# A change to a kernel

A Trainium2 kernel in raw Bass. Each change is traced through the code before it is run; then its result is given, and at the end why.

## The inputs

From the reference program:

~~~python
kernel_name = 'mk_prb_d1_jaxref_r8_2a11e2'
_drawn_inputs = setup_inputs
def setup_inputs(seed: int=0):
    np.random.seed(seed)
    _w = jnp.asarray
    def _L0_attn_setup():
        import jax, jax.numpy as jnp
        import numpy as np
        NUM_HEADS = 16
        def _rope_tables(seq_len, head_dim, dtype):
            pos = jnp.arange(seq_len, dtype=jnp.float32)
            inv = jnp.power(10000.0, -2.0 * jnp.arange(head_dim // 2, dtype=jnp.float32) / head_dim)
            ang = pos[:, None] * inv[None, :]
            cos = jnp.repeat(jnp.cos(ang), 2, axis=-1).astype(dtype)
            sin = jnp.repeat(jnp.sin(ang), 2, axis=-1).astype(dtype)
            return (cos[None, None], sin[None, None])
        def _rotate_half_interleaved(x):
            x2 = jnp.stack([-x[..., 1::2], x[..., ::2]], axis=-1)
            return x2.reshape(x.shape)
        key = jax.random.key(seed)
        k0, k1, k2, k3 = jax.random.split(key, 4)
        B, N, C = (2, 256, 128)
        s = 1.0 / np.sqrt(C)
        return {'x': jax.random.normal(k0, (B, N, C), dtype=jnp.float32), 'Wq': jax.random.normal(k1, (C, C), dtype=jnp.float32) * s, 'Wk': jax.random.normal(k2, (C, C), dtype=jnp.float32) * s, 'Wv': jax.random.normal(k3, (C, C), dtype=jnp.float32) * s}
    _L0_attn_in = _L0_attn_setup()
    def _L0_ffn_setup():
        import jax, jax.numpy as jnp
        import numpy as np
        B, S, E, H, NE, TOP_K = (4, 256, 128, 256, 8, 2)
        key = jax.random.key(seed)
        ks = jax.random.split(key, 5)
        s = 0.02
        return {'x': jax.random.normal(ks[0], (B, S, E), jnp.float32), 'w1': jax.random.normal(ks[1], (NE, E, H), jnp.float32) * s, 'b1': jnp.zeros((NE, H), jnp.float32), 'w2': jax.random.normal(ks[2], (NE, H, H), jnp.float32) * s, 'b2': jnp.zeros((NE, H), jnp.float32), 'w3': jax.random.normal(ks[3], (NE, H, E), jnp.float32) * s, 'b3': jnp.zeros((NE, E), jnp.float32), 'gate_w': jax.random.normal(ks[4], (E, NE), jnp.float32) * s, 'gate_b': jnp.zeros((NE,), jnp.float32)}
    _L0_ffn_in = _L0_ffn_setup()
    _d = {'L0_attn_x': _L0_attn_in['x'], 'L0_attn_Wq': _L0_attn_in['Wq'], 'L0_attn_Wk': _L0_attn_in['Wk'], 'L0_attn_Wv': _L0_attn_in['Wv'], 'L0_ffn_w1': _L0_ffn_in['w1'], 'L0_ffn_b1': _L0_ffn_in['b1'], 'L0_ffn_w2': _L0_ffn_in['w2'], 'L0_ffn_b2': _L0_ffn_in['b2'], 'L0_ffn_w3': _L0_ffn_in['w3'], 'L0_ffn_b3': _L0_ffn_in['b3'], 'L0_ffn_gate_w': _L0_ffn_in['gate_w'], 'L0_ffn_gate_b': _L0_ffn_in['gate_b']}
    _x0 = _d['L0_attn_x']
    _d['L0_attn_x'] = jax.random.normal(jax.random.fold_in(jax.random.key(seed), 1), (4, 1024, 128), dtype=_x0.dtype)
    del _x0
    return _d
def setup_inputs(seed=0):
    import zlib
    import numpy as np
    out = dict(_drawn_inputs(seed))
    spreads = {'L0_ffn_b1': (0.0, 0.8),
     'L0_ffn_b2': (0.0, 0.8),
     'L0_ffn_b3': (0.0, 0.333),
     'L0_ffn_gate_b': (0.0, 0.47)}
    factors = {'L0_ffn_w1': 8.0, 'L0_ffn_w2': 8.0, 'L0_ffn_w3': 8.0, 'L0_ffn_gate_w': 2.893}
    for name, (base, spread) in spreads.items():
        noise = np.random.default_rng([zlib.crc32(name.encode()), seed]).standard_normal(out[name].shape)
        drawn = base * np.exp(spread * noise) if base else spread * noise
        out[name] = jnp.asarray(drawn.astype(out[name].dtype))
    for name, factor in factors.items():
        out[name] = (out[name] * factor).astype(out[name].dtype)
    return out
~~~

## The kernel

This version passes the check below. Parts that the changes do not touch are left out, as marked.

~~~python
import concourse.bass as bass
from concourse import mybir
from contextlib import ExitStack
F32 = mybir.dt.float32
F32R = mybir.dt.float32r
I32 = mybir.dt.int32
U32 = mybir.dt.uint32
ACT = mybir.ActivationFunctionType
ALU = mybir.AluOpType
AX = mybir.AxisListType
P = 128
B, N, C = 4, 1024, 128
# ... lines 13 to 15 left out
STEPS = B * G
TILES = B * N // P
BT = N // P
HALF = N // 2
MT = N // P
# ... lines 21 to 30 stand in the diff
CYCLES = (SLOT_TILES - 3) // CYCLE
ZERO_PIECES = -(-UNIT_ROOM // 16)
UNITS = 2 * MT * 2
# ... lines 34 to 41 left out
GROUPED = 2
GATHER = 5
SAFE_SCORE = 60.0
# ... lines 45 to 51 stand in the diff
WARM_LATE = (3, 1)
FIRST_SCATTER = 66
# ... lines 54 to 62 stand in the diff
def block_ending_in(g):
    for mt, h in heads_of(g):
        if h == HG - 1:
# ... lines 66 to 77 left out
def plan_jobs():
# ... lines 79 to 83 left out
    def place(job, n):
# ... lines 85 to 100 left out
    jobs.update((divmod(n, BLOCKS), job) for n, job in turns.items())
# ... lines 102 to 114 left out
def build(nc, x, Wq, Wk, Wv, w1, b1, w2, b2, w3, b3, gw, gb, rope_cos, rope_sin, consts, out):
    ctx = ExitStack()
    with ctx:
        def sb(name, shape, dt=F32):
            return ctx.enter_context(nc.sbuf_tensor(name, shape, dt))
        def sem(name):
            return ctx.enter_context(nc.semaphore(name))
# ... lines 122 to 129 stand in the diff
        attn_all = sb("attn_all", [P, STEPS, BT, HG * D])
        cst = sb("cst", [P, CST])
        ident, before, ones = cst[:, 0:P], cst[:, P:2 * P], cst[:, 2 * P:3 * P]
        prefer = cst[:, 384:392]
# ... lines 134 to 140 stand in the diff
        probs = sb("probs", [P, PROB_RING, HG, HALF])
        o_sb = sb("o_sb", [P, HALF])
        o_rec = sb("o_rec", [P, 4 * HG])
        logits = sb("logits", [P, TILES, E_])
        gates = sb("gates", [P, TILES, 2])
        slot_i = sb("slot_i", [P, 2, TILES], I32)
        expert_i = sb("expert_i", [P, 40], I32)
        gbias = sb("gbias", [P, E_])
        b_raw = sb("b_raw", [4 * E_, P])
        b12 = sb("b12", [P, 2, E_, 2])
        zeros = sb("zeros", [P, HALF // 2])
        w_raw = sb("w_raw", [P, 3 * C])
        wT = sb("wT", [P, 4, C])
# ... lines 154 to 157 left out
        peaks = sb("peaks", [P, B])
# ... lines 159 to 163 left out
        rt = sb("rt", [P, 12, TILES, E_])
        rs = sb("rs", [P, 8, TILES])
        rcmp = sb("rcmp", [P, 40, E_])
        r8 = sb("r8", [P, 12, E_])
# ... lines 168 to 183 left out
        w1_sb = w_st[:, :, 0:HID]
        w2_sb = w_st[:, :, HID:3 * HID].rearrange("p a (k n) -> p a k n", k=2)
        w3_sb = w_st[:, :, 3 * HID:WCOLS].rearrange("p a (k n) -> p a k n", k=2)
        w_all = parts[:].bitcast(F32).rearrange("p g s n -> p (g s n)").rearrange("p (e n) -> p e n", e=E_)
        xs_sb = part(2048, 1024).rearrange("p (q n) -> p q n", q=4)
        xsT = part(3072, 512).rearrange("p (a n) -> p a n", a=2)
        h1, h2 = (part(lo, 1024).rearrange("p (a k n) -> p a k n", a=2, k=2) for lo in (3584, 4608))
        y_sb = part(5632, 512).rearrange("p (a k c) -> p a k c", a=2, k=2)
        b3_sb = part(6144, E_ * C).rearrange("p (e c) -> p e c", e=E_)
        b3_st = part(7168, 2 * C).rearrange("p (a c) -> p a c", a=2)
        b12_st = part(7424, 8).rearrange("p (a l h) -> p a l h", a=2, l=2)
        gath = part(0, 2 * GATHER * C).rearrange("p (k c) -> p k c", c=C)
# ... lines 196 to 208 left out
        y_ps = [bank(6), bank(7)]
        h1_ps, h2_ps = [bank(2), bank(3)], [bank(4), bank(5)]
        names = """x_loaded0 x_loaded0b x_loaded1 x_loaded2 x_loaded3 small_loaded gate_loaded rope_loaded0 rope_loaded1 bias_loaded
# ... lines 212 to 218 stand in the diff
            l1_done l2_done l3_done g1_done g2_done y_made y_stored0 y_stored1
            gathered combined comb_chain out_ready out_stored
            fb_loaded fb_v_loaded fb_scores fb_max fb_shift fb_exp fb_turned fb_copied fb_pv fb_chain fb_normed fb_ready fb_stored""".split()
        S = {n: sem(n) for n in names}
# ... lines 223 to 227 left out
        def _(sp):
# ... lines 229 to 231 left out
            for m in range(2):
                cols = slice(m * HALF, (m + 1) * HALF)
                sp.dma_start(cos_sb[:, cols], rope_cos[:, cols]).then_inc(rope_loaded[m], 16)
                sp.dma_start(sin_sb[:, cols], rope_sin[:, cols]).then_inc(rope_loaded[m], 16)
                if m == 0:
                    for k, bias in enumerate((b1, b2)):
                        sp.dma_start(b_raw[2 * E_ * k:2 * E_ * (k + 1), :], bias.rearrange("e (h p) -> (e h) p", p=P))\
                            .then_inc(S["small_loaded"], 16)
                    sp.dma_start(wvg[:, C:VG], gw).then_inc(S["gate_loaded"], 16)
# ... lines 241 to 259 left out
            def load_half(dst, src, t, half, signal):
                cols = slice(half * HALF, (half + 1) * HALF)
                sp.dma_start(dst[:, cols].bitcast(F32), src[bass.ds(t * P, P), cols]).then_inc(signal, 16)
# ... lines 263 to 271 left out
            def load_expert(e):
                sp.dma_start(w_all[:, e, 0:HID], w1[e]).then_inc(S["w_loaded"], 16)
                sp.dma_start(w_all[:, e, HID:3 * HID].rearrange("p (k n) -> p k n", k=2),
                             w2[e].rearrange("(k p) n -> p k n", p=P)).then_inc(S["w_loaded"], 16)
# ... lines 276 to 288 stand in the diff
                sp.wait_ge(S["aux_read"], AUX[("plain", g, 1)] + 1)
                sp.wait_ge(rot_made[u], g // 2)
# ... lines 291 to 297 left out
            for t in range(SPLIT):
                for j in range(BLOCKS):
# ... lines 300 to 310 left out
                        sp.wait_ge(S["scores_done"], group_units(t) + (KEYS_READ if t >= GROUPED else 3 * UNITS // 4))
                        load_half(k_st, k_d, t + 1, 0, S["ka_loaded"])
# ... lines 313 to 319 stand in the diff
                        store_parts(g)
                    job = JOBS.get((t, j), ("none",))
                    if job[0] == "plain" and job[2]:
                        exchange_rows(job[1])
                    if t * BLOCKS + j == EXPERT_LOADS[0]:
                        for u in range(2):
                            sp.wait_ge(hi_made[u], 2 * B)
                            sp.wait_ge(sq_made[u], 2 * B)
                        sp.dma_start(b3_sb.rearrange("p e c -> p (e c)"),
                                     b3.rearrange("(a e) c -> a (e c)", a=1).partition_broadcast(P)).then_inc(S["bias_loaded"], 16)
                        for k in range(4):
                            sp.wait_ge(parts_stored[k], 16 * B)
# ... lines 332 to 334 left out
                    if (t, j) == (SPLIT - 1, MT + 2):
                        sp.wait_ge(S["aux_read"], AUX[("bound",)] + 1)
                        sp.wait_ge(S["x_scattered"], 16 * 2 * TILES)
# ... lines 338 to 342 left out
            for n in range(2, CYCLE):
# ... lines 344 to 360 left out
            with sp.If(sp.value_load(flag_i[0:1, 0:1], min_val=0, max_val=1)):
# ... lines 362 to 366 left out
                sp.wait_ge(S["out_stored"], 16 * (B + 1))
# ... lines 368 to 370 left out
                sp.wait_ge(S["fb_stored"], 16 * B)
            sp.wait_ge(S["out_stored"], 16 * (B + 1))
        @block.gpsimd
        def _(pool):
            nc.gpsimd.memset(zeros[:], 0.0).then_inc(S["zero_made"], 1)
# ... lines 376 to 379 left out
            def rotate(g):
# ... lines 381 to 385 left out
                nc.gpsimd.tensor_tensor(rot[:, u, :], t_cos[:, u, :], t_sin[:, u, :], ALU.add).then_inc(rot_made[u], 1)
# ... lines 387 to 393 left out
            def square(g):
                u = g % 2
                pool.wait_ge(rot_made[u], g // 2 + 1)
                nc.gpsimd.tensor_tensor(square_of(g), rot[:, u, :], rot[:, u, :], ALU.mult).then_inc(sq_made[u], 1)
# ... lines 398 to 413 left out
            def scatter(i):
                for c in range(2):
                    nc.gpsimd.indirect_dma_start(
                        out=slots_x_d, out_offset=bass.IndirectOffsetOnAxis(ap=slot_i[:, c, i:i + 1].bitcast(U32), axis=0),
                        in_=xn_all[:, i, :], in_offset=None).then_inc(S["x_scattered"], 16)
            starts = plan_scatter()
            assert max(starts) <= (SPLIT - 1) * BLOCKS + MT + 2
            for t in range(SPLIT):
                for j in range(BLOCKS):
                    i = starts.get(t * BLOCKS + j)
                    if i is not None:
                        if i == 0:
                            pool.wait_ge(S["x_zeroed"], 16 * ZERO_PIECES)
                            pool.wait_ge(S["routed"], 1)
# ... lines 428 to 436 stand in the diff
            with pool.Fori(0, CYCLES) as i:
                for n in range(CYCLE):
                    store_y(i, n)
            store_y(CYCLES, 0)
            pool.wait_ge(y_stored[0], 16 * ((SLOT_TILES + 1) // 2))
            pool.wait_ge(y_stored[1], 16 * (SLOT_TILES // 2))
            for i in range(STEPS - SPLIT):
                if i >= 1:
                    pool.wait_ge(S["combined"], i)
                for k in range(min(GATHER, TILES - GATHER * i)):
                    block_done((SPLIT + i) * BLOCKS + 3 * k)
                    for c in range(2):
                        nc.gpsimd.indirect_dma_start(
                            out=gath[:, GATHER * c + k, :], out_offset=None, in_=slots_y_d,
                            in_offset=bass.IndirectOffsetOnAxis(ap=slot_i[:, c, GATHER * i + k:GATHER * i + k + 1].bitcast(U32), axis=0))\
                            .then_inc(S["gathered"], 16)
        @block.scalar
        def _(act):
            for k, w in enumerate((Wq, Wk, Wv)):
                act.dma_start(w_raw[:, k * C:(k + 1) * C], w).then_inc(S["small_loaded"], 16)
            act.dma_start(cst[:], consts).then_inc(S["small_loaded"], 16)
            act.wait_ge(S["stats_made"], 1)
            nc.scalar.activation(std[:, 0, 0:BT], std[:, 1, 0:BT], ACT.Sqrt).then_inc(S["std_made"], 1)
            act.wait_ge(S["zero_made"], 1)
# ... lines 461 to 467 left out
            nc.scalar.activation(wvg[:, 0:C], o_ps[:, 2 * C:3 * C], ACT.Copy).then_inc(S["wT_copied"], 1)
# ... lines 469 to 480 left out
            nc.scalar.activation(b12[:].rearrange("p l e h -> p (l e h)"), o_ps[:, 3 * C:3 * C + 4 * E_], ACT.Copy).then_inc(S["wT_copied"], 1)
# ... lines 482 to 504 left out
            def group_exps(t, phase, first=False):
                for g in range(GROUPS):
                    if isinstance(t, int) and (t, g) == ROUTE_EXP:
                        act.wait_ge(S["max_made"], 1)
                        nc.scalar.activation(rt[:, 1], rt[:, 0], ACT.Exp).then_inc(S["exp_made"], 1)
# ... lines 510 to 520 left out
                                         group_slot(g)[:, 0:size * HALF].rearrange("p (h n) -> p h n", n=HALF),
                                         ACT.Exp, scale=SCALE).then_inc(S["exp_done"], 1)
            group_exps(GROUPED, 0)
# ... lines 524 to 531 stand in the diff
                        ins = nc.scalar.activation(dst[:, par, k, rows], src[k][:, rows], ACT.Gelu, bias=b12_st[:, par, n, k:k + 1])
                    ins.then_inc(S[signal], 1)
            gelus(0, -2)
            gelus(0, -1)
            with act.Fori(0, CYCLES) as i:
                for n in range(CYCLE):
                    gelus(i, n)
            gelus(CYCLES, 0)
            nc.scalar.activation(fb[:, 3:4], zeros[:, 0:1], ACT.Exp)
# ... lines 541 to 552 left out
        def _(dve):
            dve.sem_inc(S["y_made"], 2)
            links = {}
            def link(ins, chain="dve_chain"):
                links[chain] = links.get(chain, 0) + 1
                ins.then_inc(S[chain], 1)
                dve.wait_ge(S[chain], links[chain])
            def statistics(lo, hi):
# ... lines 561 to 574 left out
                nc.vector.tensor_scalar(std[:, 1, t], std[:, 0, t], EPS, None, ALU.add).then_inc(S["stats_made"], 1)
# ... lines 576 to 601 left out
            def turn_parts(g):
# ... lines 603 to 611 left out
                nc.vector.tensor_tensor(t_sin[:, u, :], proj_ps[u][:, HALF:N], sin_sb[:, cols], ALU.mult).then_inc(S["proj_read"], 1)
            def rotate_first_queries():
                dve.wait_ge(S["proj_read"], 2)
                nc.vector.tensor_tensor(rot[:, 1, :], t_cos[:, 1, :], t_sin[:, 1, :], ALU.add).then_inc(rot_made[1], 1)
# ... lines 616 to 639 left out
            def peak(b):
                dve.wait_ge(S["aux_done"], AUX[("norm", b)] + 1)
                nc.vector.tensor_reduce(peaks[:, b:b + 1], aux_ps, AX.X, ALU.max).then_inc(S["aux_read"], 1)
# ... lines 643 to 649 left out
            def copy_rows(b, half):
                dve.wait_ge(S["aux_done"], AUX[("rows", b, half)] + 1)
# ... lines 652 to 659 left out
            def plain_part(g, part):
# ... lines 661 to 670 left out
                nc.vector.scalar_tensor_tensor(rot[:, u, lo:lo + HALF // 2], aux_ps[:, 0:HALF // 2], -1.0, sin_sb[:, cols],
                                               ALU.mult, ALU.mult).then_inc(S["aux_read"], 1)
            def join_parts(g, stage):
                u = g % 2
                if stage == 0:
                    dve.wait_ge(exchanged[u], 32 * (g // 2 - 1))
                    nc.vector.tensor_tensor(rot[:, u, :], t_cos[:, u, :], t_sin[:, u, :], ALU.add).then_inc(rot_made[u], 1)
# ... lines 678 to 684 left out
                else:
                    dve.wait_ge(S["aux_done"], AUX[("norm", g // 4 - 1)] + 1)
                    nc.vector.tensor_tensor(square_of(g), rot[:, u, :], rot[:, u, :], ALU.mult).then_inc(sq_made[u], 1)
# ... lines 688 to 690 left out
            def normalise(t, half):
# ... lines 692 to 695 left out
                nc.vector.tensor_tensor(attn_all[:, bass.ds(t, 1), 4 * half:4 * half + 4, :].rearrange("p a k (h d) -> p (a k h) d", d=D),
                                        o[:, :, 0:D], o_rec[:].rearrange("p (a b) -> p a b", b=1).to_broadcast([P, 4 * HG, D]),
                                        ALU.mult).then_inc(S["aux_read"], 1)
                dve.wait_ge(S["aux_read"], aux_of_turn(t, half) + 1)
            def per_tile(a):
                return a.rearrange("p (k a) -> p k a", a=1).to_broadcast([P, TILES, E_])
            def route(n):
                prefer_b = prefer.rearrange("p (a e) -> p a e", a=1).to_broadcast([P, TILES, E_])
# ... lines 704 to 713 stand in the diff
                    dve.wait_ge(S["aux_read"], AUX[("values", B - 1, BT // 2 - 1)] + 1)
                    link(nc.vector.tensor_reduce(rs[:, 0], logits[:], AX.X, ALU.max))
                    nc.vector.tensor_tensor(rt[:, 0], logits[:], per_tile(rs[:, 0]), ALU.subtract).then_inc(S["max_made"], 1)
                elif n == 1:
                    dve.wait_ge(S["exp_made"], 1)
                    link(nc.vector.tensor_reduce(rs[:, 1], rt[:, 1], AX.X, ALU.add))
                    link(nc.vector.reciprocal(rs[:, 2], rs[:, 1]))
                elif n == 2:
                    link(nc.vector.tensor_tensor(rt[:, 2], rt[:, 1], per_tile(rs[:, 2]), ALU.mult))
                    link(nc.vector.tensor_reduce(gates[:, :, 0], rt[:, 2], AX.X, ALU.max))
                elif n == 3:
                    link(nc.vector.tensor_tensor(rt[:, 6], rt[:, 2], per_tile(gates[:, :, 0]), ALU.is_equal))
                    link(nc.vector.tensor_tensor(rt[:, 7], rt[:, 6], prefer_b, ALU.mult))
                elif n == 4:
                    link(nc.vector.tensor_reduce(rs[:, 3], rt[:, 7], AX.X, ALU.max))
                    link(nc.vector.tensor_tensor(rt[:, 4], rt[:, 7], per_tile(rs[:, 3]), ALU.is_equal))
                elif n == 5:
                    link(nc.vector.scalar_tensor_tensor(rt[:, 3], rt[:, 4], -2.0, rt[:, 2], ALU.mult, ALU.add))
                    link(nc.vector.tensor_reduce(gates[:, :, 1], rt[:, 3], AX.X, ALU.max))
                elif n == 6:
                    link(nc.vector.tensor_tensor(rt[:, 6], rt[:, 3], per_tile(gates[:, :, 1]), ALU.is_equal))
                    link(nc.vector.tensor_tensor(rt[:, 7], rt[:, 6], prefer_b, ALU.mult))
                elif n == 7:
                    link(nc.vector.tensor_reduce(rs[:, 3], rt[:, 7], AX.X, ALU.max))
                    link(nc.vector.tensor_tensor(rt[:, 5], rt[:, 7], per_tile(rs[:, 3]), ALU.is_equal))
                elif n == 8:
                    nc.vector.tensor_tensor(rt[:, 8], rt[:, 4], rt[:, 5], ALU.add).then_inc(S["masks_made"], 1)
                    nc.vector.memset(rt[:, 7], 1.0)
                    link(nc.vector.memset(rcmp[:], 1.0))
                elif n == 9:
                    dve.wait_ge(S["aux_read"], AUX[("count",)] + 1)
                    for e in range(E_ // 2):
                        ins = nc.vector.tensor_tensor_scan(rt[:, 10, :, e], rt[:, 7, :, e], rt[:, 9, :, e], 0.0, ALU.mult, ALU.add)
                    link(ins)
                elif n == 10:
                    for e in range(E_ // 2, E_):
                        ins = nc.vector.tensor_tensor_scan(rt[:, 10, :, e], rt[:, 7, :, e], rt[:, 9, :, e], 0.0, ALU.mult, ALU.add)
                    link(ins)
                elif n == 11:
                    link(nc.vector.tensor_tensor(rt[:, 6], count_b, fill_b, ALU.is_gt))
                    nc.vector.tensor_reduce(pairs, rt[:, 6, 1::2, :].rearrange("p k e -> p e k"), AX.X, ALU.add)
                    link(nc.vector.tensor_reduce(r8[:, 1], rt[:, 6, 0::2, :].rearrange("p k e -> p e k"), AX.X, ALU.add))
                elif n == 12:
                    nc.vector.tensor_tensor_scan(pairs_to, rcmp[:, 0, :], pairs, 0.0, ALU.mult, ALU.add)
                    link(nc.vector.tensor_tensor(odd, r8[:, 1], pairs, ALU.subtract))
                    link(nc.vector.tensor_tensor_scan(odd_to, rcmp[:, 0, :], odd, 0.0, ALU.mult, ALU.add))
                elif n == 13:
# ... lines 761 to 768 stand in the diff
                elif n == 15:
                    link(nc.vector.tensor_tensor(rt[:, 6], rt[:, 10], rt[:, 9], ALU.subtract))
                    link(nc.vector.tensor_tensor(rt[:, 7], rt[:, 6], rt[:, 11], ALU.add))
                elif n == 16:
                    nc.vector.tensor_tensor(rt[:, 6], rt[:, 7], per_expert(base), ALU.add)
                    link(nc.vector.tensor_tensor(rt[:, 9], rt[:, 7], per_expert(paired), ALU.is_ge))
                    link(nc.vector.tensor_tensor(rt[:, 10], rt[:, 9], per_expert(shift), ALU.mult))
                elif n == 17:
                    link(nc.vector.tensor_tensor(rt[:, 9], rt[:, 6], rt[:, 10], ALU.add))
                    nc.vector.tensor_tensor(rt[:, 7], rt[:, 4], rt[:, 9], ALU.mult)
                    link(nc.vector.tensor_tensor(rt[:, 6], rt[:, 5], rt[:, 9], ALU.mult))
                elif n == 18:
                    nc.vector.tensor_reduce(rs[:, 4], rt[:, 7], AX.X, ALU.add)
# ... lines 782 to 796 stand in the diff
                dve.wait_ge(S["aux_done"], n + 1)
                nc.vector.tensor_copy(rt[:, 11], aux_ps[:, 0:TILES * E_].rearrange("p (k e) -> p k e", e=E_))
                nc.vector.tensor_copy(rt[:, 9], aux_ps[:, TILES * E_:2 * TILES * E_].rearrange("p (k e) -> p k e", e=E_))\
                    .then_inc(S["aux_read"], 1)
            def make_flag():
                dve.wait_ge(S["aux_done"], AUX[("bound",)] + 1)
                tops = rcmp[0:1].rearrange("a k e -> a (k e)")[:, 0:64 * B].rearrange("a (b w) -> a b w", b=B)
                halves = aux_ps[0:1, :].rearrange("a (b w) -> a b w", b=B)
                link(nc.vector.tensor_copy(tops, halves[:, :, 0:64]))
                link(nc.vector.tensor_tensor(tops, tops, halves[:, :, 64:128], ALU.max))
                link(nc.vector.tensor_tensor(tops[:, :, 0:16], tops[:, :, 0:16], tops[:, :, 32:48], ALU.mult))
                link(nc.vector.tensor_reduce(bound_row[:, 0:1], tops[:, :, 0:16], AX.XY, ALU.max))
                link(nc.vector.tensor_scalar(bound_row[:, 1:2], bound_row[:, 0:1], (SAFE_SCORE / SCALE) ** 2, None, ALU.is_le))
                nc.vector.tensor_scalar(flag_i[:], bound_row[:, 1:2], -1.0, 1.0, ALU.mult, ALU.add).then_inc(S["flag_made"], 1)
# ... lines 811 to 818 stand in the diff
                nc.vector.transpose(xsT[:, n % 2, rows], xs_sb[:, q, rows]).then_inc(S["xsT_made"], 1)
            def expert_of(j):
                return dve.value_load(expert_i[0:1, bass.ds(j, 1)], min_val=0, max_val=E_ - 1)
            def stage_front(j, par, e, first=False):
                if not first:
                    dve.wait_ge(S["g2_done"], j - 1)
                nc.vector.tensor_copy(b12_st[:, par], b12[:, :, bass.ds(e, 1), :].rearrange("p l a h -> p l (a h)"))
                nc.vector.tensor_copy(w_st[:, par, 0:3 * HID], w_all[:, bass.ds(e, 1), 0:3 * HID].rearrange("p a n -> p (a n)"))\
                    .then_inc(S["wa_made"], 1)
            def stage_back(j, par, e, first=False):
                if not first:
                    dve.wait_ge(S["l3_done"], j - 1)
                    dve.wait_ge(S["y_made"], j + 1)
                nc.vector.tensor_copy(b3_st[:, par], b3_sb[:, bass.ds(e, 1), :].rearrange("p a c -> p (a c)"))
# ... lines 833 to 839 stand in the diff
                if not first:
                    dve.wait_ge(y_stored[par], (j - par) * 8)
                nc.vector.tensor_tensor(y_sb[:, par, 0:units], y_ps[par][:, 0:units * C].rearrange("p (k c) -> p k c", c=C),
                                        b3_st[:, par:par + 1, :].to_broadcast([P, units, C]), ALU.add).then_inc(S["y_made"], 1)
            for t in range(SPLIT):
                for j in range(BLOCKS):
# ... lines 846 to 851 left out
                    if job[0] == "rows":
# ... lines 853 to 876 left out
                        prepare_rows(2 + t)
                    if t == SPLIT - 1 and j in STAGED:
# ... lines 879 to 885 stand in the diff
                        route(ROUTE[(t, j)])
            turn_rows(0, -2, True)
            turn_rows(0, -1, True)
            copy_o(SPLIT - 1, 1)
# ... lines 890 to 897 stand in the diff
                    finish_y(i, n - 2, first)
                elif first:
                    finish_y(0, n - 2, True)
                else:
                    finish_y(i - 1, n - 2 + CYCLE)
                stage_back(j, par, e)
            for n in range(CYCLE):
                expert_turn(0, n, n < 2)
            with dve.Fori(1, CYCLES) as i:
                for n in range(CYCLE):
                    expert_turn(i, n)
            expert_turn(CYCLES, 0)
            finish_y(CYCLES - 1, CYCLE - 1)
            finish_y(CYCLES, 0)
            def combine(i, tiles=GATHER):
# ... lines 913 to 916 left out
                for c in range(2):
                    for k in range(tiles):
                        tile = bass.ds(i * GATHER + k, 1)
                        xt = x_all[:, tile, :].rearrange("p a c -> p (a c)")
                        ins = nc.vector.scalar_tensor_tensor(xt, gath[:, GATHER * c + k, :], gates[:, tile, c], xt, ALU.mult, ALU.add)
# ... lines 922 to 924 left out
            def finish_rows(tile, tiles):
                b, k = tile // BT, tile % BT
                def rows(a):
# ... lines 928 to 941 left out
            dve.wait_ge(S["x_scattered"], 16 * 2 * TILES)
            for b in range(B - 1):
                finish_rows(b * BT, BT).then_inc(S["out_ready"], 1)
            finish_rows((B - 1) * BT, BT // 2).then_inc(S["out_ready"], 1)
            copy_o(last, 1)
            normalise(last, 1)
            finish_rows((B - 1) * BT + BT // 2, BT // 2).then_inc(S["out_ready"], 1)
            dve.wait_ge(S["flag_made"], 1)
            with dve.If(dve.value_load(flag_i[0:1, 0:1], min_val=0, max_val=1)):
                dve.sem_inc(S["fb_normed"], 1)
                with dve.Fori(0, STEPS) as t:
                    nc.vector.tensor_copy(v_st[:, :, :, 0:D], v_all[:, bass.ds(t, 1), :, :].rearrange("p a m (h d) -> p (a m) h d", d=D))\
                        .then_inc(S["fb_v_loaded"], 1)
                    for n in range(HG * MT):
                        h, nt = divmod(n, MT)
                        dve.wait_ge(S["fb_scores"], t * (HG * MT) + (n + 1))
                        nc.vector.tensor_reduce(fb[:, 0:1], score_ps[0], AX.X, ALU.max).then_inc(S["fb_max"], 1)
                        dve.wait_ge(S["fb_max"], t * (HG * MT) + (n + 1))
                        nc.vector.tensor_scalar(fb[:, 1:2], fb[:, 0:1], -SCALE, None, ALU.mult).then_inc(S["fb_shift"], 1)
# ... lines 961 to 965 left out
                        nc.vector.tensor_scalar(attn_all[:, bass.ds(t, 1), nt, h * D:(h + 1) * D].rearrange("p a c -> p (a c)"),
                                                o_ps[:, 0:D], fb[:, 2:3], None, ALU.mult).then_inc(S["fb_normed"], 1)
                dve.wait_ge(S["fb_normed"], STEPS * HG * MT + 1)
                dve.wait_ge(S["out_stored"], 16 * (B + 1))
# ... lines 970 to 972 left out
        def _(pe):
            pe.sem_inc(S["pv_done"], BLOCKS)
            pe.wait_ge(S["zero_made"], 1)
# ... lines 976 to 980 left out
            nc.tensor.transpose(o_ps[:, 3 * C:3 * C + 4 * E_], b_raw[:], ident[0:4 * E_, 0:4 * E_]).then_inc(S["wT_made"], 1)
# ... lines 982 to 1031 left out
            def count_tokens():
                free_aux(AUX[("count",)])
                pe.wait_ge(S["masks_made"], 1)
                masks = rt[:, 8].rearrange("p k e -> p (k e)")
                nc.tensor.matmul(aux_ps[:, 0:TILES * E_], before, masks, start=True, stop=True)
                nc.tensor.matmul(aux_ps[:, TILES * E_:2 * TILES * E_], ones, masks, start=True, stop=True).then_inc(S["aux_done"], 1)
# ... lines 1038 to 1075 left out
            def turn(t, half):
                free_aux(aux_of_turn(t, half))
                pe.wait_ge(S["o_copied"], t * 2 + (half + 1))
                for k in range(4):
# ... lines 1080 to 1101 stand in the diff
                pe.wait_ge(S["y_made"], j + 1)
                for m in range(units):
                    for k in range(2):
                        ins = nc.tensor.matmul(y_ps[par][:, m * C:(m + 1) * C], h2[:, par, k, m * P:(m + 1) * P],
                                               w3_sb[:, par, k, :], start=(k == 0), stop=(k == 1))
                ins.then_inc(S["l3_done"], 1)
            def extra_piece(t, j):
                job = JOBS.get((t, j), ("none",))
                if job[0] == "rows":
# ... lines 1111 to 1124 left out
            def group_scores(t, g, first=False):
                half = g // HALF_GROUPS
                pairs = heads_of(g)
# ... lines 1128 to 1254 left out
def _constants():
    import numpy as np
    d = np.arange(C) % D
    inv = np.power(np.float32(10000.0), (np.float32(-2.0) * np.arange(D // 2, dtype=np.float32) / np.float32(D)).astype(np.float32))
    ang = (np.arange(N, dtype=np.float32)[:, None] * inv.astype(np.float32)[None, :]).astype(np.float32)
# ... lines 1260 to 1274 stand in the diff
    import numpy as _np
    import concourse.bacc as _bacc
    from concourse import mybir as _mybir
# ... lines 1278 to 1284 left out
    for name, a in zip(("rope_cos", "rope_sin", "consts"), _constants()):
        arrays[f"in_{name}_dram"] = a
        args.append(nc.dram_tensor(f"in_{name}_dram", a.shape, _mybir.dt.from_np(a.dtype), kind="ExternalInput").ap())
    args.append(nc.dram_tensor("out_0_dram", (B, N, C), F32, kind="ExternalOutput").ap())
# ... lines 1289 to 1291 left out
~~~

## The check

Each version is built for the chip and then run in the instruction-level simulator with its race detector on. The run must end, and the outputs must be finite and agree with the reference within bounds. A version can fail by a data race, a semaphore race, a deadlock, NaN or inf, wrong values, a read of memory that it has not written, or a refusal by the build. The simulator fills memory that was never written with NaN and refuses most reads of bytes that still belong to an earlier tile.

## Change 1, to the kernel above

~~~diff
--- before.py
+++ after.py
@@ -21,10 +21,9 @@
 SCALE = float(D) ** -0.5
 EPS = 1e-5
 E_, HID = 8, 256
-UNIT = 128
-ST = 2 * UNIT
-UNIT_ROOM = (2 * B * N + E_ * (UNIT - 1)) // UNIT
-PAIRS = 2 * B * N // ST
+ST = 128
+UNIT_ROOM = (2 * B * N + E_ * (ST - 1)) // ST
+PAIRS = B * N // ST
 SINGLES = UNIT_ROOM - 2 * PAIRS
 SLOT_TILES = PAIRS + SINGLES
 CYCLE = 12
@@ -45,7 +44,7 @@
 ROWS = 4 * D
 WCOLS = 4 * HID
 VG = C + E_
-CST = 3 * P + 8 + 40 + 32 + 32 + 40
+CST = 3 * P + 8 + 40 + 32 + 32
 RSQRT_GUESS = 0x5F3759DF
 WARM = 10
 WARM_AGAIN = 4
@@ -54,9 +53,8 @@
 def slot_tile(i, n):
     singles = (n + 6) // 6
     if n % 6 == 5:
-        return i * CYCLE + (n + 2), 1, i * 2 + (2 * PAIRS + singles)
-    return i * CYCLE + (n + 2), 2, i * (CYCLE - 2) * 2 + (n + 2 - singles) * 2
-TILE_ORDER = [slot_tile(i, n) for i in range(CYCLES) for n in range(-2 if i == 0 else 0, CYCLE)] + [slot_tile(CYCLES, 0)]
+        return i * CYCLE + (n + 2), 1, i * 2 + (2 * PAIRS + singles), i * 2 + (PAIRS + singles)
+    return i * CYCLE + (n + 2), 2, i * (CYCLE - 2) * 2 + (n + 2 - singles) * 2, i * (CYCLE - 2) + (n + 2 - singles)
 def heads_of(g):
     r = g % HALF_GROUPS
     return [divmod(n, HG) for n in range(3 * r, min(3 * r + 3, MT * HG))]
@@ -122,8 +120,8 @@
         def dram(name, shape, dt=F32):
             return nc.dram_tensor(name, shape, dt, kind="Internal").ap()
         q_d, k_d = dram("q_d", (STEPS * P, N)), dram("k_d", (STEPS * P, N))
-        slots_x_d = dram("slots_x_d", (ZERO_PIECES * 16 * UNIT, C))
-        slots_y_d = dram("slots_y_d", (UNIT_ROOM * UNIT, C))
+        slots_x_d = dram("slots_x_d", (ZERO_PIECES * 16 * ST, C))
+        slots_y_d = dram("slots_y_d", (UNIT_ROOM * ST, C))
         x_all = sb("x_all", [P, TILES, C])
         xn_all = sb("xn_all", [P, TILES, C])
         v_all = sb("v_all", [P, STEPS, MT, HG * D])
@@ -134,7 +132,6 @@
         iota_tile = cst[:, 392:432]
         iota_fill = cst[:, 432:464]
         head_of = cst[:, 464:496]
-        odd_tile = cst[:, 496:536]
         k_st = sb("k_st", [P, N], F32R)
         q_st = sb("q_st", [P, N], F32R)
         v_st = sb("v_st", [P, MT, HG, 32])
@@ -212,7 +209,7 @@
             wT_made wT_copied stats_made std_made rows_made batch_rows_made trans_done xnT0_made proj_done proj_read
             rot_made0 rot_made1 hi_made0 hi_made1 again_made0 again_made1 lo_made0 lo_made1 sq_made0 sq_made1 parts_stored0 parts_stored1 parts_stored2 parts_stored3
             exchanged0 exchanged1 parts_cleared k00_loaded v0_done v0_copied v0_read aux_done aux_read dve_chain dve_pro_chain
-            max_made exp_made masks_made experts_made routed zero_made x_zeroed x_scattered
+            max_made exp_made masks_made routed zero_made x_zeroed x_scattered
             st_init ka_loaded kb_loaded q0_loaded q1_loaded v_loaded scores_done exp_done pv_done
             o_copied norm_chain flag_made
             w_loaded wa_made wb_made xs_in0 xs_in1 xs_in2 xs_in3 xsT_made
@@ -276,13 +273,13 @@
                 sp.dma_start(w_all[:, e, 3 * HID:WCOLS].rearrange("p (k n) -> p k n", k=2),
                              w3[e].rearrange("(k p) n -> p k n", p=P)).then_inc(S["w_loaded"], 16)
             def load_rows(i, n, first=False):
-                j, units, unit = slot_tile(i, n)
+                j, units, unit, _ = slot_tile(i, n)
                 q = (n + 2) % 4
                 if not first:
                     sp.wait_ge(S["xsT_made"], j - 3)
                 for c in range(4):
-                    sp.dma_start(xs_sb[32 * c:32 * c + 32, q, 0:units * UNIT].rearrange("r (t c) -> r t c", c=32),
-                                 slots_x_d[bass.ds(unit * UNIT, units * UNIT), 32 * c:32 * c + 32].rearrange("(t r) c -> r t c", r=32))\
+                    sp.dma_start(xs_sb[32 * c:32 * c + 32, q, 0:units * ST].rearrange("r (t c) -> r t c", c=32),
+                                 slots_x_d[bass.ds(unit * ST, units * ST), 32 * c:32 * c + 32].rearrange("(t r) c -> r t c", r=32))\
                         .then_inc(xs_in[q], 16)
             def exchange_rows(g):
                 u = g % 2
@@ -313,7 +310,7 @@
                     if t == 1 and 2 <= j < 2 + ZERO_PIECES:
                         r = j - 2
                         sp.wait_ge(S["scores_done"], t * UNITS + 2 * j)
-                        sp.dma_start(slots_x_d[r * 16 * UNIT:(r + 1) * 16 * UNIT, :].rearrange("(p a j) c -> p a (j c)", p=P, a=4),
+                        sp.dma_start(slots_x_d[r * 16 * ST:(r + 1) * 16 * ST, :].rearrange("(p a j) c -> p a (j c)", p=P, a=4),
                                      parts[:, :, 3, :].bitcast(F32)).then_inc(S["x_zeroed"], 16)
                     g = JOINS.get(divmod(t * BLOCKS + j - 3, BLOCKS))
                     if g is not None:
@@ -428,9 +425,9 @@
                         block_done(t * BLOCKS + j)
                         scatter(i)
             def store_y(i, n):
-                j, units, unit = slot_tile(i, n)
+                j, units, unit, _ = slot_tile(i, n)
                 pool.wait_ge(S["y_made"], j + 3)
-                pool.dma_start(slots_y_d[bass.ds(unit * UNIT, units * UNIT), :].rearrange("(k p) c -> p k c", p=P),
+                pool.dma_start(slots_y_d[bass.ds(unit * ST, units * ST), :].rearrange("(k p) c -> p k c", p=P),
                                y_sb[:, n % 2, 0:units]).then_inc(y_stored[n % 2], 16)
             store_y(0, -2)
             store_y(0, -1)
@@ -524,8 +521,8 @@
             for t in range(GROUPED + 1, SPLIT):
                 group_exps(t, t % 2)
             def gelus(i, tile):
-                j, units, _ = slot_tile(i, tile)
-                rows, par = slice(0, units * UNIT), tile % 2
+                j, units = slot_tile(i, tile)[0:2]
+                rows, par = slice(0, units * ST), tile % 2
                 for n, (ready, signal, src, dst) in enumerate((("l1_done", "g1_done", h1_ps, h1), ("l2_done", "g2_done", h2_ps, h2))):
                     for k in range(2):
                         act.wait_ge(S[ready], j * 2 + (k + 1))
@@ -704,10 +701,8 @@
                 fill_b = iota_fill.rearrange("p (k a) -> p k a", a=1).to_broadcast([P, TILES, E_])
                 count_b = rt[:, 10, TILES - 1:TILES, :].to_broadcast([P, TILES, E_])
                 tile_b = iota_tile.rearrange("p (k a) -> p k a", a=1).to_broadcast([P, 40, E_])
-                experts, singles = (rt[:, k].rearrange("p k e -> p (k e)")[:, 0:40] for k in (0, 2))
-                odd_tile_b = odd_tile.rearrange("p (k a) -> p k a", a=1).to_broadcast([P, 40, E_])
+                experts = rt[:, 0].rearrange("p k e -> p (k e)")[:, 0:40]
                 pairs, odd, pairs_to, odd_to, paired, base, shift = (r8[:, k:k + 1].rearrange("p a e -> p (a e)") for k in (0, 2, 3, 4, 7, 8, 11))
-                pairs_to_b, odd_to_b = (r8[:, k:k + 1].to_broadcast([P, 40, E_]) for k in (3, 4))
                 def per_expert(a):
                     return a.rearrange("p (k e) -> p k e", k=1).to_broadcast([P, TILES, E_])
                 if n == 0:
@@ -761,8 +756,8 @@
                     nc.vector.tensor_tensor(r8[:, 5], pairs_to, pairs, ALU.subtract)
                     nc.vector.tensor_scalar(paired, pairs, float(ST), None, ALU.mult)
                     link(nc.vector.tensor_tensor(r8[:, 6], odd_to, odd, ALU.subtract))
-                    nc.vector.tensor_scalar(base, r8[:, 5], float(ST), None, ALU.mult)
-                    link(nc.vector.tensor_scalar(r8[:, 9], r8[:, 6], -float(UNIT), float(UNIT * (UNIT_ROOM - 1)), ALU.mult, ALU.add))
+                    nc.vector.tensor_scalar(base, r8[:, 5], float(2 * ST), None, ALU.mult)
+                    link(nc.vector.tensor_scalar(r8[:, 9], r8[:, 6], -float(ST), float(ST * (UNIT_ROOM - 1)), ALU.mult, ALU.add))
                 elif n == 14:
                     link(nc.vector.tensor_tensor(r8[:, 10], r8[:, 9], paired, ALU.subtract))
                     link(nc.vector.tensor_tensor(shift, r8[:, 10], base, ALU.subtract))
@@ -782,15 +777,17 @@
                     link(nc.vector.tensor_reduce(rs[:, 5], rt[:, 6], AX.X, ALU.add))
                     nc.vector.tensor_copy(slot_i[:], rs[:, 4:6]).then_inc(S["routed"], 1)
                 elif n == 19:
-                    link(nc.vector.tensor_tensor(rcmp[:], pairs_to_b, tile_b, ALU.is_le))
-                    nc.vector.tensor_reduce(experts, rcmp[:], AX.X, ALU.add).then_inc(S["experts_made"], 1)
-                    dve.wait_ge(S["experts_made"], 1)
-                    link(nc.vector.tensor_tensor(rcmp[:], odd_to_b, odd_tile_b, ALU.is_le))
+                    link(nc.vector.tensor_tensor(rcmp[:, 0:PAIRS], pairs_to.rearrange("p (k e) -> p k e", k=1).to_broadcast([P, PAIRS, E_]),
+                                                 tile_b[:, 0:PAIRS], ALU.is_le))
+                    link(nc.vector.tensor_reduce(experts[:, 0:PAIRS], rcmp[:, 0:PAIRS], AX.X, ALU.add))
+                    nc.vector.tensor_scalar(r8[:, 5], pairs_to, 2.0, -float(PAIRS), ALU.mult, ALU.add)
+                    link(nc.vector.tensor_scalar(r8[:, 6], odd_to, -1.0, float(PAIRS + SINGLES - 1), ALU.mult, ALU.add))
                 elif n == 20:
-                    link(nc.vector.tensor_reduce(singles, rcmp[:], AX.X, ALU.add))
-                    link(nc.vector.tensor_tensor(rt[:, 1].rearrange("p k e -> p (k e)")[:, 0:40], experts, singles, ALU.min))
-                    nc.vector.tensor_scalar(expert_i[:], rt[:, 1].rearrange("p k e -> p (k e)")[:, 0:40], float(E_ - 1), None, ALU.min)\
-                        .then_inc(S["routed"], 1)
+                    nc.vector.tensor_tensor(rcmp[:, 0:8], r8[:, 5:6].to_broadcast([P, 8, E_]), tile_b[:, PAIRS:40], ALU.is_le)
+                    link(nc.vector.tensor_tensor(rcmp[:, 8:16], r8[:, 6:7].to_broadcast([P, 8, E_]), tile_b[:, PAIRS:40], ALU.is_ge))
+                    link(nc.vector.tensor_reduce(rs[:, 6, 0:16], rcmp[:, 0:16], AX.X, ALU.add))
+                    link(nc.vector.tensor_tensor(experts[:, PAIRS:40], rs[:, 6, 0:8], rs[:, 6, 8:16], ALU.min))
+                    nc.vector.tensor_scalar(expert_i[:], experts, float(E_ - 1), None, ALU.min).then_inc(S["routed"], 1)
                     dve.wait_ge(S["routed"], 2)
             def read_counts():
                 n = AUX[("count",)]
@@ -811,8 +808,8 @@
                 dve.wait_ge(S["flag_made"], 1)
                 nc.vector.tensor_copy(bound_row[:, 0:1], bound_row[:, 1:2]).then_inc(S["aux_read"], 1)
             def turn_rows(i, n, first=False):
-                j, units, _ = slot_tile(i, n)
-                q, rows = (n + 2) % 4, slice(0, units * UNIT)
+                j, units = slot_tile(i, n)[0:2]
+                q, rows = (n + 2) % 4, slice(0, units * ST)
                 dve.wait_ge(xs_in[q], i * (CYCLE * 16) + ((n + 2) // 4 * 64 + 64))
                 if not first:
                     dve.wait_ge(S["l1_done"], j * 2 - 2)
@@ -833,7 +830,7 @@
                 nc.vector.tensor_copy(w_st[:, par, 3 * HID:WCOLS], w_all[:, bass.ds(e, 1), 3 * HID:WCOLS].rearrange("p a n -> p (a n)"))\
                     .then_inc(S["wb_made"], 1)
             def finish_y(i, n, first=False):
-                j, units, _ = slot_tile(i, n)
+                j, units = slot_tile(i, n)[0:2]
                 par = n % 2
                 dve.wait_ge(S["l3_done"], j + 1)
                 dve.wait_ge(S["wb_made"], j + 1)
@@ -879,7 +876,7 @@
                         n = STAGED.index(j)
                         dve.wait_ge(S["w_loaded"], 16 * 3 * E_)
                         dve.wait_ge(S["bias_loaded"], 16)
-                        e = expert_of(n)
+                        e = expert_of(slot_tile(0, n - 2)[3])
                         stage_front(n, n, e, True)
                         stage_back(n, n, e, True)
                     if (t, j) in ROUTE:
@@ -890,8 +887,9 @@
             load_v(SPLIT, 1)
             normalise(SPLIT - 1, 1)
             def expert_turn(i, n, first=False):
-                j, par = slot_tile(i, n)[0], n % 2
-                e = expert_of(j)
+                j, _, _, place = slot_tile(i, n)
+                par = n % 2
+                e = expert_of(place)
                 turn_rows(i, n)
                 stage_front(j, par, e)
                 if n >= 2:
@@ -1080,22 +1078,22 @@
                     ins = nc.tensor.transpose(aux_ps[:, k * P:(k + 1) * P], o_sb[:, k * P:(k + 1) * P], ident)
                 ins.then_inc(S["aux_done"], 1)
             def layer1(i, n):
-                j, units, _ = slot_tile(i, n)
+                j, units = slot_tile(i, n)[0:2]
                 pe.wait_ge(S["wa_made"], j + 1)
                 pe.wait_ge(S["xsT_made"], j + 1)
                 for m in range(2):
-                    nc.tensor.matmul(h1_ps[m][:, 0:units * UNIT], w1_sb[:, n % 2, m * P:(m + 1) * P],
-                                     xsT[:, n % 2, 0:units * UNIT], start=True, stop=True).then_inc(S["l1_done"], 1)
+                    nc.tensor.matmul(h1_ps[m][:, 0:units * ST], w1_sb[:, n % 2, m * P:(m + 1) * P],
+                                     xsT[:, n % 2, 0:units * ST], start=True, stop=True).then_inc(S["l1_done"], 1)
             def layer2(i, n):
-                j, units, _ = slot_tile(i, n)
+                j, units = slot_tile(i, n)[0:2]
                 pe.wait_ge(S["g1_done"], j + 1)
                 for m in range(2):
                     for k in range(2):
-                        ins = nc.tensor.matmul(h2_ps[m][:, 0:units * UNIT], w2_sb[:, n % 2, k, m * P:(m + 1) * P],
-                                               h1[:, n % 2, k, 0:units * UNIT], start=(k == 0), stop=(k == 1))
+                        ins = nc.tensor.matmul(h2_ps[m][:, 0:units * ST], w2_sb[:, n % 2, k, m * P:(m + 1) * P],
+                                               h1[:, n % 2, k, 0:units * ST], start=(k == 0), stop=(k == 1))
                     ins.then_inc(S["l2_done"], 1)
             def layer3(i, n):
-                j, units, _ = slot_tile(i, n)
+                j, units = slot_tile(i, n)[0:2]
                 par = n % 2
                 pe.wait_ge(S["wb_made"], j + 1)
                 pe.wait_ge(S["g2_done"], j + 1)
@@ -1260,15 +1258,13 @@
     cos, sin = np.cos(ang).astype(np.float32), np.sin(ang).astype(np.float32)
     rope_cos = np.ascontiguousarray(cos[:, d // 2].T)
     rope_sin = np.ascontiguousarray(sin[:, d // 2].T * np.where(d % 2, 1, -1).astype(np.float32)[:, None])
-    consts = np.zeros((P, CST), np.float32)
+    consts = np.zeros((P, 3 * P + 8 + 40 + 32 + 32), np.float32)
     consts[:, 0:P] = np.eye(P)
     consts[:, P:2 * P] = np.arange(P)[:, None] < np.arange(P)[None, :]
     consts[:, 2 * P:3 * P] = 1
     consts[:, 384:392] = E_ - np.arange(E_)
-    for j, units, unit in TILE_ORDER:
-        consts[:, 392 + j] = unit // 2
-        consts[:, 496 + j] = 2 * B * N if units == 2 else UNIT_ROOM - 1 - unit
-    consts[:, 432:464] = UNIT * np.arange(32)
+    consts[:, 392:432] = np.arange(40)
+    consts[:, 432:464] = ST * np.arange(32)
     consts[:, 464:480] = np.arange(P)[:, None] // D == np.arange(H)[None, :]
     return rope_cos, rope_sin, consts
 def kernel(**inputs):
~~~

### Trace

1. The hunks in order.
- Constants: `UNIT` goes, `ST` becomes 128, and `PAIRS` is rewritten.
- `CST` loses 40 columns.
- `slot_tile` returns a fourth value, `place`, and `TILE_ORDER` goes.
- `slots_x_d` and `slots_y_d` are sized with `ST`.
- `odd_tile` and the semaphore `experts_made` go.
- `load_rows`, the zeroing DMA, `store_y`, `gelus`, `turn_rows`, `finish_y` and `layer1` to `layer3` swap `UNIT` for `ST`, change their unpacking, or both.
- `route`: views are dropped, n == 13 has new factors, and n == 19 and n == 20 are rewritten over `rcmp`, `r8`, `rs`, `rt[:, 0]` and `expert_i`.
- `expert_of` is given `place`.
- `_constants` writes a plain iota.

2. Sizes. `B*N` is 4096. `UNIT_ROOM` = (8192 + 8*127)//128 = 9208//128 = 71 in both versions. `PAIRS` was 8192/256 = 32 and is now 4096/128 = 32. `SINGLES` = 7, `SLOT_TILES` = 39, `CYCLES` = 3 and `ZERO_PIECES` = 5 are unchanged. `slots_x_d` has 5*16*128 = 10240 rows and `slots_y_d` has 71*128 = 9088 rows. The geometry keeps its numbers.

3. Does `CST` still match its array and slices? 384+8+40+32+32 = 496, and `consts` has that width. The last slice is `cst[:, 464:496]`, so the removed block was the tail. Closed.

4. Does `place` agree with the table order? Tile n=-2 has singles 0, unit 0, place 0. Tile n=-1 gives -1 % 6 = 5, one unit, unit 64, place 32. At n=5 singles is 1, giving unit 65 and place 33. At i=1, n=0, singles is 1, giving place 10+2-1 = 11 and unit 22. The trailing tile (3, 0) has place 31 and unit 62. Pair tiles have unit = 2*place, and single tiles have unit = 64+s at place 32+s. The staged turns use `slot_tile(0, n - 2)[3]`, which gives places 0 and 32. Consistent.

5. Does the new table compute the right expert? For pair places, the count of `pairs_to <= k` gives the expert of pair k. For places 32+s, `r8[:, 5]` is 2*pairs_to-32, so comparing it with 32+s tests 2*pairs_to <= 64+s. `r8[:, 6]` is 38-odd_to, so the test against 32+s is odd_to <= 6-s, the singles counted down from unit 70. The minimum of both and the cap at 7 follow. `rs[:, 6, 0:16]` fits 32 columns and `rcmp[:, 0:16]` fits 40 rows.

6. Are the new dependent reads waited for? At n == 19 the compare is linked before its reduction. The plain write of `r8[:, 5]` is followed by a linked write of `r8[:, 6]` before n == 20 reads either. At n == 20 the first compare is plain and the second is linked before the reduction. Every later consumer stands behind a `link`. The wait that went with `experts_made` is replaced by a link on the `experts` reduction. The Trainium skill on VectorE says a same-engine read after a write can be stale without a semaphore or one intervening operation; here each producer is the linked operation or the one just before it. `routed` still gets two increments before `dve.wait_ge(S["routed"], 2)`.

7. Slot arithmetic, including unchanged lines that use `ST`. At n == 11, `rt[:, 6]` is count > 128*k, since `iota_fill` is `ST * np.arange(32)`. `pairs` sums over odd k, so it is floor(units/2), the number of 256-row tiles. `base` is `r8[:, 5]` times `2 * ST` = 256, matching the old factor. The context line between them, `nc.vector.tensor_scalar(paired, pairs, float(ST), None, ALU.mult)`, is unmodified. Its factor was 256 and is now 128.

8. Is `paired` a row count needing 256 per pair? At n == 16, `rt[:, 9]` marks position >= `paired`, and those positions are moved by `shift`. n == 14 makes `shift` = r8[9] - paired - base, so a moved token lands at r8[9] + position - paired. r8[9] = 128*(70 - singles before). With 1024 tokens on expert 0: units = 8, pairs = 4, paired = 512 where the pair tiles hold 1024 rows. Tokens 512 to 1023 go to 8960 + 0 to 511, that is, rows 8960 to 9471. Under the old factor none moved. The fault is real.

9. How far does it reach? For expert 0 no singles come before, so r8[9] is 8960. With any count above 256, count - 128*pairs exceeds 128: count 257 has units 3, pairs 1, remainder 129, last slot 9088. The 8192 selections over eight experts average 1024, so such counts are ordinary. Expert 1 starts at 8960 or 8832, so its moved rows collide with those of expert 0.

10. What meets this first? The scatter writes `slots_x_d`, whose 10240 rows take 9471, so ordinary counts do not overrun it. Colliding rows lose tokens; the Trainium skill on DMA says duplicate destinations within one DMA leave one writer's data. `load_rows` and `store_y` cover only units 0 to 70, with zeroed rows, so the expert layers stay finite. The final gather reads `in_=slots_y_d` by `slot_i`, with no bound argument; that tensor ends at row 9087, and indices such as 9471 lie past it.

11. Could the collisions appear as a DRAM race instead? The scatters are issued without waits on earlier scatters, and their targets depend on data; whether the detector resolves single rows is not printed. If the gather were tolerated past its end, the collided rows would still give finite wrong output.

12. Forecast. The table rewrite, constants and waits hold together. The unscaled `paired` is decisive and met on every schedule: half of each large expert's tokens are sent into the few single units and past the end of `slots_y_d`. The first definite failure expected is the out-of-bounds gather. Wrong values come next, and a race on colliding scatter rows is less likely.

Verdict before the run: it reads memory that it has not written, or goes out of bounds (chance of passing: 3 in 100).

### Result

The version failed with a data race.

~~~text
RaceCondition: Single-core race (core 0)
WRITE(slots_x_d) without proper synchronization with prior op WRITE(slots_x_d) that updates x_scattered to 512, but this WRITE only waited on x_scattered >= 0. Both are SDMA packets (numbered per (queue, engine) ring, over the whole run, in the order their producers registered them): prior is packet #31 on SWDGE queue 0 (qPoolDynamic) engine 7; current is packet #32 on SWDGE queue 0 (qPoolDynamic) engine 1: different SDMA engines of one queue, and nothing but a waited semaphore orders packets across engines. Remedy: wait the earlier DMA's semaphore before issuing the later one, or keep every p [cut]
Prior Instruction I-1049 :  PL DMACopy out=[dt.float32@slots_x_d_set:[[128, 10240], [1, 128]]] in=[dt.float32@xn_all_set+1920:[[4096, 128], [1, 128]], dt.uint32@slot_i_set+47:[[64, 128], [1, 1]], R[Pool_last_index_1047]] queue=qPoolDynamic mode=Copy oob_is_err=True cce_op=AluOpType.bypass single_packet=False ant_dge_precooked=False  update:S[x_scattered]+=16
Current Instruction I-1053 :  PL DMACopy out=[dt.float32@slots_x_d_set:[[128, 10240], [1, 128]]] in=[dt.float32@xn_all_set+2048:[[4096, 128], [1, 128]], dt.uint32@slot_i_set+16:[[64, 128], [1, 1]], R[Pool_last_index_1051]] queue=qPoolDynamic mode=Copy oob_is_err=True cce_op=AluOpType.bypass single_packet=False ant_dge_precooked=False  update:S[x_scattered]+=16
~~~

## Trying a fix

Steps 7 to 9 found it: `paired` multiplies `pairs` by `float(ST)`, now 128 instead of 256. The message shows tile 15's second scatter (`slot_i`+47, `x_scattered` to 512) and tile 16's first (`slot_i`+16) colliding in `slots_x_d`. The factor must be `2 * ST`.

~~~diff
--- before.py
+++ after.py
@@ -755,5 +755,5 @@
                 elif n == 13:
                     nc.vector.tensor_tensor(r8[:, 5], pairs_to, pairs, ALU.subtract)
-                    nc.vector.tensor_scalar(paired, pairs, float(ST), None, ALU.mult)
+                    nc.vector.tensor_scalar(paired, pairs, float(2 * ST), None, ALU.mult)
                     link(nc.vector.tensor_tensor(r8[:, 6], odd_to, odd, ALU.subtract))
                     nc.vector.tensor_scalar(base, r8[:, 5], float(2 * ST), None, ALU.mult)
~~~

With 256 rows per pair, only an expert's last odd unit moves, at most 128 rows counted down from unit 70. Every selection then has its own slot below row 9088, so the unwaited scatters touch distinct rows and the gather stays in bounds. The patch adds no instruction or storage. The remaining risk is the rewritten expert table, whose arithmetic and links agree with the tile order, or a left-out line that still expects `ST` to be 256. Chance of passing: 94 in 100.

The patched version passed the check.

The run confirms that 256 rows per pair removes the race and that the rewritten expert table passes with it (the patched version was not run on a chip). The patch cures the fault by making slots distinct. It adds no wait and gives up neither an overlap nor any part of the change. The gather's bounds were not tested alone, since the failing run stopped at the scatters.

## Why change 1 failed

The deciding rule is in the message and in the Trainium skill on DMA: these scatters' packets ride different SDMA engines of one queue, and, as the message puts it, nothing but a waited semaphore orders packets across engines. `scatter` waits on no earlier scatter. Before the change only distinct slots protected these lines. A chip would be harmed: two tokens share one row, so one is lost in either order (not run).

The trace in hindsight. Steps 7 to 9 reached the cause; steps 10 and 12 ranked its effects wrongly. Step 10 named "The final gather" among what meets the fault first, and step 12 and the verdict forecast its out-of-bounds read, though the scatters run in the `SPLIT` loop, long before `slots_y_d` is read. Step 10 also cited the rule for duplicates within one DMA, while the collision reported here falls between DMAs of different tiles.

Step 11 left open "whether the detector resolves single rows" and step 12 called a race "less likely". The passing kernel answers that: all its scatters name `out=slots_x_d` and `scatter` has no wait on `x_scattered`, so a pass needs rows told apart. Colliding rows with no wait on the earlier scatter were then the first failure.

The second effect, rows past 9087 in the gather, follows from the code, but no run reached it. The patched version lacks it: at most 128 positions per expert are moved, all to one single unit that belongs to that expert alone.

To carry over. When a change gives a constant a new value under its old name, check each unedited line that uses it; if computed scatter indices then collide, look first for a wait on the earlier scatter, before any later reader. Such a wait would only quiet the race, since one row would still be lost; the indices must be made distinct.
